# Linear layer with per-sequence LoRA, bias and residual

A Trainium2 kernel in raw Bass, and a series of changes to it. Each change is traced through the code, then its result is given.

The kernel adds a linear layer, its bias and a per-sequence LoRA term to `x`, working on 64 tiles of 128 rows, two sequences to a tile. The identity is added into the weight's diagonal on GpSimd, so the residual comes out of the same matmul; weights, tiles and adapters are turned in 32×32 blocks on VectorE and split into a high part (ScalarE copy) and a low part (VectorE subtract) for three float32r passes. TensorE accumulates base and `h` columns in PSUM, turns `h`, and adds the LoRA product; VectorE adds the bias into `result`, which the sync engine stores. The SBUF buffers that DMA refills for each tile, `x_raw`, `a_raw` and `b_raw`, have two slots chosen by `b`, while `x_turned` and `a_turned` have one. Explicit semaphores, most of them counted by tile or panel, order the engines against each other, and a prologue prepares the weights and the first tiles.

## The reference

~~~python
import numpy as np
import jax
import jax.numpy as jnp
def _softmax(x, axis=-1):
    return jax.nn.softmax(x, axis=axis)
def _gelu(x):
    return jax.nn.gelu(x, approximate=True)
def _silu(x):
    return jax.nn.silu(x)
def _sigmoid(x):
    return jax.nn.sigmoid(x)
def _layernorm(x, axis=-1, eps=1e-05):
    m = jnp.mean(x, axis=axis, keepdims=True)
    v = jnp.var(x, axis=axis, keepdims=True)
    return (x - m) / jnp.sqrt(v + eps)
def _scatter_add(tgt, idx, src, axis=0):
    return tgt.at[idx].add(src)
def _segment_sum(src, seg, n):
    return jax.ops.segment_sum(src, seg, n)
kernel_name = 'mk_cond_resid_d1_seqx_r4_be2393'
def setup_inputs(seed: int=0):
    np.random.seed(seed)
    _w = jnp.asarray
    def _rec_inputs():
        import jax
        import jax.numpy as jnp
        _rk = jax.random.key(seed)
        x = -0.000125 + 0.9999 * jax.random.normal(jax.random.fold_in(_rk, 1), (128, 64, 1024), jnp.float32)
        _lenS = 64 - jax.random.randint(jax.random.fold_in(_rk, 7), (128,), 0, max(1, 64 // 4) + 1, jnp.int32)
        _lenS2 = 64 - jax.random.randint(jax.random.fold_in(_rk, 8), (128,), 0, max(1, 64 // 4) + 1, jnp.int32)
        itok_B_6_15 = jax.random.randint(jax.random.fold_in(_rk, 11), (128,), 6, 16, jnp.int32)
        return (x, itok_B_6_15)
    x, itok_B_6_15 = _rec_inputs()
    def _L0_cond_setup():
        import jax, jax.numpy as jnp
        import numpy as np
        B, S, D_IN, D_OUT = (4, 512, 1024, 1024)
        RANK, MAX_LORAS = (16, 32)
        key = jax.random.key(seed)
        ks = jax.random.split(key, 6)
        x = jax.random.normal(ks[0], (B, S, D_IN), dtype=jnp.float32)
        adapter_ids = jax.random.randint(ks[1], (B,), 0, MAX_LORAS)
        base_weight = jax.random.normal(ks[2], (D_OUT, D_IN), dtype=jnp.float32) * D_IN ** (-0.5)
        base_bias = jax.random.normal(ks[3], (D_OUT,), dtype=jnp.float32) * 0.01
        lora_A_w = jax.random.normal(ks[4], (MAX_LORAS, RANK, D_IN), dtype=jnp.float32) * D_IN ** (-0.5)
        lora_B_w = jax.random.normal(ks[5], (MAX_LORAS, D_OUT, RANK), dtype=jnp.float32) * RANK ** (-0.5)
        return {'x': x, 'adapter_ids': adapter_ids, 'base_weight': base_weight, 'base_bias': base_bias, 'lora_A_w': lora_A_w, 'lora_B_w': lora_B_w}
    _L0_cond_all = _L0_cond_setup()
    _L0_cond_in = {k: v for k, v in _L0_cond_all.items() if k in ('base_weight', 'base_bias', 'lora_A_w', 'lora_B_w')}
    del _L0_cond_all
    return {'x': x, 'itok_B_6_15': itok_B_6_15, 'L0_cond_base_weight': _L0_cond_in['base_weight'], 'L0_cond_base_bias': _L0_cond_in['base_bias'], 'L0_cond_lora_A_w': _L0_cond_in['lora_A_w'], 'L0_cond_lora_B_w': _L0_cond_in['lora_B_w']}
def reference(x, itok_B_6_15, L0_cond_base_weight, L0_cond_base_bias, L0_cond_lora_A_w, L0_cond_lora_B_w):
    import jax
    import jax.numpy as jnp
    def _L0_cond_ref(x, adapter_ids, base_weight, base_bias, lora_A_w, lora_B_w):
        import jax, jax.numpy as jnp
        import numpy as np
        B, S, D_IN, D_OUT = (4, 512, 1024, 1024)
        RANK, MAX_LORAS = (16, 32)
        result = jnp.einsum('bsd,od->bso', x, base_weight) + base_bias
        A = lora_A_w[adapter_ids]
        Bw = lora_B_w[adapter_ids]
        h = jnp.einsum('bsd,brd->bsr', x, A)
        lora_out = jnp.einsum('bsr,bor->bso', h, Bw)
        result = result + lora_out
        return result.astype(x.dtype)
    x = x + _L0_cond_ref(x, itok_B_6_15, L0_cond_base_weight, L0_cond_base_bias, L0_cond_lora_A_w, L0_cond_lora_B_w)
    return x
_drawn_inputs = setup_inputs
def setup_inputs(seed=0):
    import zlib
    import numpy as np
    out = dict(_drawn_inputs(seed))
    spreads = {}
    factors = {'L0_cond_base_bias': 8.0}
    for name, (base, spread) in spreads.items():
        noise = np.random.default_rng([zlib.crc32(name.encode()), seed]).standard_normal(out[name].shape)
        drawn = base * np.exp(spread * noise) if base else spread * noise
        out[name] = jnp.asarray(drawn.astype(out[name].dtype))
    for name, factor in factors.items():
        out[name] = (out[name] * factor).astype(out[name].dtype)
    return out
~~~

## The kernel

This version passes the check below.

~~~python
from contextlib import ExitStack
import concourse.bass as bass
from concourse import mybir
P = 128
Q = 32
GROUP = 256
ALU = mybir.AluOpType
F32 = mybir.dt.float32
F32R = mybir.dt.float32r
I32 = mybir.dt.int32
def lora_residual(nc, x, ids, weight, bias, lora_a, lora_b, out):
    NSEQ, S, D = x.shape
    DOUT = weight.shape[0]
    NADAPT, R, _ = lora_a.shape
    NQ = P // Q
    DQ = D // NQ
    KT = DQ // Q
    SPT = P // S
    TILES = NSEQ // SPT
    XB = P // Q
    NG = DOUT // GROUP
    PPG = GROUP // P
    NW = DOUT // P
    OPT = DOUT // Q
    SIDE = DOUT - GROUP
    COLS = DOUT + 2 * Q
    assert SPT * R == Q and TILES % 2 == 0 and D == DOUT and OPT == Q and NG == 4
    def at(o):
        return o if o < SIDE else o + Q
    A_AT = (SIDE, SIDE + Q + GROUP)
    PIECES = [
        [(0, 2 * GROUP, 0, 0), (2 * GROUP, GROUP, 2 * GROUP, 0), (SIDE, GROUP + Q, SIDE, Q)],
        [(0, 2 * GROUP, 0, 0), (2 * GROUP, GROUP, 2 * GROUP, 0), (SIDE + Q, GROUP + Q, SIDE, 0)],
    ]
    H_AT = (0, GROUP)
    OUT_N = (2 * GROUP, GROUP, GROUP)
    GROUP_ORDER = [0, NG - 1, 1, 2]
    PANEL_ORDER = [PPG * g + i for g in GROUP_ORDER for i in range(PPG)]
    x_rows = x.rearrange("n s d -> (n s) d")
    out_rows = out.rearrange("n s d -> (n s) d")
    with ExitStack() as ctx:
        def sb(name, shape, dt=F32):
            return ctx.enter_context(nc.sbuf_tensor(name, shape, dt))
        def psum(name, shape):
            return ctx.enter_context(nc.psum_tensor(name, shape, F32))
        def sem(name):
            return ctx.enter_context(nc.semaphore(name))
        w_raw = sb("w_raw", [P, NW, XB, DQ])
        w_turned = sb("w_turned", [P, 2, KT, P])
        w_high = sb("w_high", [P, KT, COLS], F32R)
        w_low = sb("w_low", [P, KT, COLS], F32R)
        x_raw = sb("x_raw", [P, 2, XB, DQ])
        x_turned = sb("x_turned", [P, KT, P])
        x_split = sb("x_split", [P, 2, 2, KT, P], F32R)
        a_raw = sb("a_raw", [P, 2, SPT, R * D // P])
        a_turned = sb("a_turned", [P, KT, Q])
        b_raw = sb("b_raw", [Q, 2, SPT, OPT * R])
        b_turned = sb("b_turned", [Q, DOUT])
        b_moving = sb("b_moving", [P, DOUT], F32R)
        h_split = sb("h_split", [P, 3, Q], F32R)
        h_stat = sb("h_stat", [P, P], F32R)
        ident = sb("ident", [P, P])
        ident32 = sb("ident32", [P, Q])
        bias_all = sb("bias_all", [P, DOUT])
        result = sb("result", [P, 2, DOUT])
        ids_in = sb("ids_in", [1, NSEQ], I32)
        ids_f = sb("ids_f", [1, NSEQ])
        ids_neg = sb("ids_neg", [1, NSEQ])
        ids_ok = sb("ids_ok", [1, NSEQ], I32)
        acc = [[psum(f"acc{b}{n}", [P, 2 * GROUP]) for n in range(3)] for b in range(2)]
        h_turned = psum("h_turned", [P, 2 * GROUP])
        ids_landed = sem("ids_landed")
        bias_landed = sem("bias_landed")
        w_landed = [sem(f"w_landed{g}") for g in range(NG)]
        x_landed = [sem(f"x_landed{b}") for b in range(2)]
        a_landed = [sem(f"a_landed{b}") for b in range(2)]
        b_landed = [sem(f"b_landed{b}") for b in range(2)]
        stored = [sem(f"stored{b}") for b in range(2)]
        zeroed = sem("zeroed")
        h_zeroed = sem("h_zeroed")
        ident_ready = sem("ident_ready")
        ids_step = sem("ids_step")
        w_plus_i = sem("w_plus_i")
        w_is_turned = sem("w_is_turned")
        w_high_ready = sem("w_high_ready")
        w_ready = sem("w_ready")
        x_is_turned = sem("x_is_turned")
        x_high_ready = sem("x_high_ready")
        x_ready = sem("x_ready")
        a_is_turned = sem("a_is_turned")
        a_high_ready = sem("a_high_ready")
        a_ready = sem("a_ready")
        b_is_turned = sem("b_is_turned")
        b_high_ready = sem("b_high_ready")
        b_ready = sem("b_ready")
        h_done = sem("h_done")
        h_high_ready = sem("h_high_ready")
        h_split_ready = sem("h_split_ready")
        h_is_turned = sem("h_is_turned")
        h_stat_ready = sem("h_stat_ready")
        base_done = sem("base_done")
        lora_done = sem("lora_done")
        result_ready = sem("result_ready")
        def from_tile(first, t):
            return not isinstance(t, int) or t >= first
        def steps(eng, one_step):
            with eng.Fori(1, TILES // 2 - 1) as pair:
                one_step(2 * pair, 0, pair, True, True)
                one_step(2 * pair + 1, 1, pair, True, True)
            one_step(TILES - 2, 0, TILES // 2 - 1, False, True)
            one_step(TILES - 1, 1, TILES // 2 - 1, False, False)
        block = ctx.enter_context(nc.Block())
        def load_w(eng, g):
            for q in range(NQ):
                eng.dma_start(
                    w_raw[Q * q:Q * q + Q, PPG * g:PPG * g + PPG].rearrange("p i k c -> p (i k) c"),
                    weight[GROUP * g:GROUP * g + GROUP, DQ * q:DQ * q + DQ].rearrange("(k p) c -> p k c", p=Q),
                ).then_inc(w_landed[g], 16)
        @block.sync
        def _(sp):
            def adapters(t):
                return [sp.value_load(ids_ok[0:1, bass.ds(SPT * t + s, 1)], min_val=0, max_val=NADAPT - 1)
                        for s in range(SPT)]
            def load_x(t, b):
                if from_tile(2, t):
                    sp.wait_ge(x_is_turned, t - 1)
                for q in range(NQ):
                    sp.dma_start(
                        x_raw[Q * q:Q * q + Q, b],
                        x_rows[bass.ds(P * t, P), DQ * q:DQ * q + DQ].rearrange("(k p) c -> p k c", p=Q),
                    ).then_inc(x_landed[b], 16)
            def load_a(t, b):
                chosen = adapters(t)
                if from_tile(2, t):
                    sp.wait_ge(a_is_turned, t - 1)
                for s in range(SPT):
                    sp.dma_start(
                        a_raw[:, b, s, :],
                        lora_a[bass.ds(chosen[s], 1)].rearrange("a r (v c) -> (a v) r c", c=R * D // P),
                    ).then_inc(a_landed[b], 16)
            def load_b(t, b):
                chosen = adapters(t)
                if from_tile(2, t):
                    sp.wait_ge(b_is_turned, t - 1)
                for s in range(SPT):
                    sp.dma_start(
                        b_raw[:, b, s, :],
                        lora_b[bass.ds(chosen[s], 1)].rearrange("a (p o) r -> (a p) (o r)", p=Q),
                    ).then_inc(b_landed[b], 16)
            def store(t, b):
                sp.wait_ge(result_ready, t + 1)
                sp.dma_start(out_rows[bass.ds(P * t, P), :], result[:, b, :]).then_inc(stored[b], 16)
            sp.dma_start(ids_in[:, :], ids.rearrange("(a n) -> a n", a=1)).then_inc(ids_landed, 16)
            load_x(0, 0)
            load_x(1, 1)
            sp.wait_ge(ids_step, 4)
            load_a(0, 0)
            load_a(1, 1)
            load_w(sp, GROUP_ORDER[2])
            load_w(sp, GROUP_ORDER[3])
            load_b(0, 0)
            load_b(1, 1)
            sp.dma_start(bias_all[:, :], bias.rearrange("(a n) -> a n", a=1).to_broadcast([P, DOUT])
                         ).then_inc(bias_landed, 16)
            load_x(2, 0)
            load_x(3, 1)
            load_a(2, 0)
            load_a(3, 1)
            load_b(2, 0)
            store(0, 0)
            def step(t, b, pair, two_more, one_more):
                if two_more:
                    load_x(t + 2, b)
                    load_a(t + 2, b)
                if one_more:
                    load_b(t + 1, 1 - b)
                store(t - 1, 1 - b)
            steps(sp, step)
            store(TILES - 1, 1)
            for b in range(2):
                sp.wait_ge(stored[b], 16 * (TILES // 2))
        @block.gpsimd
        def _(pool):
            for tile in (ident, ident32):
                nc.gpsimd.memset(tile[:, :], 0.0).then_inc(zeroed, 1)
            nc.gpsimd.memset(h_split[:, :, :].bitcast(F32), 0.0).then_inc(h_zeroed, 1)
            pool.wait_ge(zeroed, 2)
            for q in range(NQ):
                nc.gpsimd.affine_select(out=ident32[:, :], in_=ident32[:, :], compare_op=ALU.not_equal,
                                        fill=1.0, base=-Q * q, pattern=[[-1, Q]],
                                        channel_multiplier=1).then_inc(ident_ready, 1)
                pool.wait_ge(ident_ready, q + 1)
            nc.gpsimd.affine_select(out=ident[:, :], in_=ident[:, :], compare_op=ALU.not_equal, fill=1.0,
                                    base=0, pattern=[[-1, P]], channel_multiplier=1).then_inc(ident_ready, 1)
            pool.wait_ge(ident_ready, NQ + 1)
            for n, i in enumerate(PANEL_ORDER):
                if n % PPG == 0:
                    if n > 0:
                        pool.wait_ge(w_plus_i, XB * n)
                    pool.wait_ge(w_landed[i // PPG], 16 * NQ)
                q, c = P * i // DQ, P * i % DQ
                for k in range(XB):
                    diagonal = w_raw[Q * q:Q * q + Q, i, k, c + Q * k:c + Q * k + Q]
                    nc.gpsimd.tensor_tensor(diagonal, diagonal, ident32[Q * q:Q * q + Q, :],
                                            ALU.add).then_inc(w_plus_i, 1)
        @block.scalar
        def _(act):
            def high_x(t, b):
                act.wait_ge(x_is_turned, t + 1)
                if from_tile(2, t):
                    act.wait_ge(base_done, t - 1)
                nc.scalar.copy(x_split[:, b, 0], x_turned[:, :, :]).then_inc(x_high_ready, 1)
            def high_a(t, b):
                act.wait_ge(a_is_turned, t + 1)
                if from_tile(2, t):
                    act.wait_ge(base_done, t - 1)
                nc.scalar.copy(w_high[:, :, A_AT[b]:A_AT[b] + Q], a_turned[:, :, :]).then_inc(a_high_ready, 1)
            def high_b(t):
                act.wait_ge(b_is_turned, t + 1)
                if from_tile(1, t):
                    act.wait_ge(lora_done, t)
                nc.scalar.copy(b_moving[0:Q, :], b_turned[:, :])
                nc.scalar.copy(b_moving[Q:2 * Q, :], b_turned[:, :]).then_inc(b_high_ready, 1)
            def copy_h(t):
                act.wait_ge(h_is_turned, t + 1)
                nc.scalar.copy(h_stat[0:3 * Q, :], h_turned[0:3 * Q, 0:P]).then_inc(h_stat_ready, 1)
            def high_w(n):
                i = PANEL_ORDER[n]
                act.wait_ge(w_is_turned, n + 1)
                nc.scalar.copy(w_high[:, :, at(P * i):at(P * i) + P], w_turned[:, n % 2]).then_inc(w_high_ready, 1)
            load_w(act, GROUP_ORDER[0])
            load_w(act, GROUP_ORDER[1])
            high_x(0, 0)
            high_w(0)
            high_w(1)
            high_x(1, 1)
            high_a(0, 0)
            high_a(1, 1)
            for n in range(2, NW):
                high_w(n)
            copy_h(0)
            high_b(0)
            high_x(2, 0)
            high_a(2, 0)
            high_b(1)
            def step(t, b, pair, two_more, one_more):
                if one_more:
                    high_x(t + 1, 1 - b)
                    high_a(t + 1, 1 - b)
                copy_h(t - 1)
                high_b(t)
            steps(act, step)
            copy_h(TILES - 1)
        @block.tensor
        def _(pe):
            PASSES = ((0, w_high), (0, w_low), (1, w_high))
            def turn_h(t):
                pe.wait_ge(h_split_ready, t + 1)
                nc.tensor.transpose(h_turned[0:3 * Q, 0:P],
                                    h_split[:, :, :].bitcast(F32).rearrange("p a c -> p (a c)"),
                                    ident[:, :]).then_inc(h_is_turned, 1)
            def lora(t, b):
                pe.wait_ge(h_stat_ready, t + 1)
                pe.wait_ge(b_ready, t + 1)
                for n, (_, _, first, begin) in enumerate(PIECES[b]):
                    mm = nc.tensor.matmul(acc[b][n][:, begin:begin + OUT_N[n]], h_stat[0:3 * Q, :],
                                          b_moving[0:3 * Q, first:first + OUT_N[n]],
                                          start=False, stop=True, skip_group_check=True)
                mm.then_inc(lora_done, 1)
            def group(g, t):
                n = {0: 0, 1: 0, 2: 1, 3: 2}[g]
                col, width = (PIECES[t][2][0:2] if g == NG - 1 else (GROUP * g, GROUP))
                begin = GROUP * (g % 2) if n == 0 else 0
                for k in range(KT):
                    for part, w in PASSES:
                        mm = nc.tensor.matmul(acc[t][n][:, begin:begin + width], x_split[:, t, part, k, :],
                                              w[:, k, col:col + width],
                                              start=(begin == 0 and k == 0 and part == 0 and w is w_high),
                                              stop=False, skip_group_check=True)
                return mm
            pe.wait_ge(w_ready, PPG)
            for t in range(2):
                pe.wait_ge(x_ready, t + 1)
                group(GROUP_ORDER[0], t)
            pe.wait_ge(w_ready, 2 * PPG)
            for t in range(2):
                pe.wait_ge(a_ready, t + 1)
                group(GROUP_ORDER[1], t).then_inc(h_done, 1)
            pe.wait_ge(w_ready, 3 * PPG)
            group(GROUP_ORDER[2], 0)
            group(GROUP_ORDER[2], 1)
            pe.wait_ge(ident_ready, NQ + 1)
            turn_h(0)
            pe.wait_ge(w_ready, 4 * PPG)
            group(GROUP_ORDER[3], 0).then_inc(base_done, 1)
            lora(0, 0)
            group(GROUP_ORDER[3], 1).then_inc(base_done, 1)
            def step(t, b, pair, two_more, one_more):
                pe.wait_ge(x_ready, t + 1)
                pe.wait_ge(a_ready, t + 1)
                pe.wait_ge(result_ready, t - 1)
                for k in range(KT):
                    for part, w in PASSES:
                        for n, (col, width, _, _) in enumerate(PIECES[b]):
                            mm = nc.tensor.matmul(acc[b][n][:, 0:width], x_split[:, b, part, k, :],
                                                  w[:, k, col:col + width],
                                                  start=(k == 0 and part == 0 and w is w_high),
                                                  stop=False, skip_group_check=True)
                    if k == KT - 1:
                        mm.then_inc(base_done, 1)
                    if k == 2:
                        turn_h(t - 1)
                    if k == 4:
                        lora(t - 1, 1 - b)
            steps(pe, step)
            turn_h(TILES - 1)
            lora(TILES - 1, 1)
        @block.vector
        def _(dve):
            def turn_x(t, b, landed):
                dve.wait_ge(x_landed[b], 16 * NQ * landed)
                if from_tile(1, t):
                    dve.wait_ge(x_ready, t)
                nc.vector.transpose(
                    x_turned[:, :, :].rearrange("p j (k c) -> p k j c", c=Q),
                    x_raw[:, b].rearrange("p k (j c) -> p k j c", c=Q),
                ).then_inc(x_is_turned, 1)
            def low_x(t, b):
                dve.wait_ge(x_high_ready, t + 1)
                nc.vector.tensor_tensor(x_split[:, b, 1], x_turned[:, :, :], x_split[:, b, 0].bitcast(F32),
                                        ALU.subtract).then_inc(x_ready, 1)
            def turn_a(t, b, landed):
                dve.wait_ge(a_landed[b], 16 * SPT * landed)
                if from_tile(1, t):
                    dve.wait_ge(a_ready, t)
                turned = a_turned[:, :, :].rearrange("p (u j) (s r) -> p s j u r", u=Q // R, s=SPT)
                for s in range(SPT):
                    ins = nc.vector.transpose(turned[:, s], a_raw[:, b, s, :])
                ins.then_inc(a_is_turned, 1)
            def low_a(t, b):
                dve.wait_ge(a_high_ready, t + 1)
                cols = slice(A_AT[b], A_AT[b] + Q)
                nc.vector.tensor_tensor(w_low[:, :, cols], a_turned[:, :, :], w_high[:, :, cols].bitcast(F32),
                                        ALU.subtract).then_inc(a_ready, 1)
            def split_h(t, b):
                dve.wait_ge(h_done if isinstance(t, int) and t < 2 else base_done, t + 1)
                if from_tile(1, t):
                    dve.wait_ge(h_is_turned, t)
                def own(s):
                    own_h = acc[b][2][S * s:S * s + S, H_AT[b] + R * s:H_AT[b] + R * s + R]
                    return own_h, h_split[S * s:S * s + S, :, R * s:R * s + R]
                for s in range(SPT):
                    own_h, parts = own(s)
                    for part in (0, 2):
                        nc.vector.tensor_copy(parts[:, part, :], own_h).then_inc(h_high_ready, 1)
                dve.wait_ge(h_high_ready, 2 * SPT * (t + 1))
                for s in range(SPT):
                    own_h, parts = own(s)
                    ins = nc.vector.tensor_tensor(parts[:, 1, :], own_h, parts[:, 0, :].bitcast(F32), ALU.subtract)
                ins.then_inc(h_split_ready, 1)
            def turn_b(t, b, landed):
                dve.wait_ge(b_landed[b], 16 * SPT * landed)
                if from_tile(1, t):
                    dve.wait_ge(b_ready, t)
                nc.vector.transpose(
                    b_turned[:, :].rearrange("p (c o) -> p o c", c=Q),
                    b_raw[:, b].rearrange("p s (o r) -> p o s r", r=R),
                ).then_inc(b_is_turned, 1)
            def low_b(t):
                dve.wait_ge(b_high_ready, t + 1)
                nc.vector.tensor_tensor(b_moving[2 * Q:3 * Q, :], b_turned[:, :], b_moving[0:Q, :].bitcast(F32),
                                        ALU.subtract).then_inc(b_ready, 1)
            def finish(t, b, landed):
                dve.wait_ge(lora_done, t + 1)
                if from_tile(2, t):
                    dve.wait_ge(stored[b], 16 * landed)
                for n, (_, _, first, begin) in enumerate(PIECES[b]):
                    cols = slice(first, first + OUT_N[n])
                    ins = nc.vector.tensor_tensor(result[:, b, cols], acc[b][n][:, begin:begin + OUT_N[n]],
                                                  bias_all[:, cols], ALU.add)
                ins.then_inc(result_ready, 1)
            def turn_w(n):
                i = PANEL_ORDER[n]
                dve.wait_ge(w_plus_i, XB * (n + 1))
                if n >= 2:
                    dve.wait_ge(w_ready, n - 1)
                nc.vector.transpose(
                    w_turned[:, n % 2].rearrange("p j (k c) -> p k j c", c=Q),
                    w_raw[:, i].rearrange("p k (j c) -> p k j c", c=Q),
                ).then_inc(w_is_turned, 1)
            def low_w(n):
                i = PANEL_ORDER[n]
                dve.wait_ge(w_high_ready, n + 1)
                cols = slice(at(P * i), at(P * i) + P)
                nc.vector.tensor_tensor(w_low[:, :, cols], w_turned[:, n % 2], w_high[:, :, cols].bitcast(F32),
                                        ALU.subtract).then_inc(w_ready, 1)
            turn_x(0, 0, 1)
            dve.wait_ge(ids_landed, 16)
            nc.vector.tensor_copy(ids_f[:, :], ids_in[:, :]).then_inc(ids_step, 1)
            dve.wait_ge(ids_step, 1)
            nc.vector.tensor_scalar(ids_neg[:, :], ids_f[:, :], 0.0, float(NADAPT), ALU.is_lt, ALU.mult).then_inc(ids_step, 1)
            dve.wait_ge(ids_step, 2)
            nc.vector.tensor_tensor(ids_f[:, :], ids_f[:, :], ids_neg[:, :], ALU.add).then_inc(ids_step, 1)
            dve.wait_ge(ids_step, 3)
            nc.vector.tensor_scalar(ids_ok[:, :], ids_f[:, :], 0.0, float(NADAPT - 1), ALU.max, ALU.min).then_inc(ids_step, 1)
            low_x(0, 0)
            turn_w(0)
            turn_w(1)
            low_w(0)
            low_w(1)
            turn_x(1, 1, 1)
            turn_a(0, 0, 1)
            low_x(1, 1)
            low_a(0, 0)
            turn_a(1, 1, 1)
            low_a(1, 1)
            for n in range(2, NW):
                turn_w(n)
                low_w(n)
            dve.wait_ge(h_zeroed, 1)
            split_h(0, 0)
            turn_b(0, 0, 1)
            low_b(0)
            turn_x(2, 0, 2)
            turn_a(2, 0, 2)
            low_x(2, 0)
            low_a(2, 0)
            dve.wait_ge(bias_landed, 16)
            finish(0, 0, 0)
            turn_b(1, 1, 1)
            low_b(1)
            def step(t, b, pair, two_more, one_more):
                split_h(t - 1, 1 - b)
                if one_more:
                    turn_x(t + 1, 1 - b, pair + 1 + b)
                    turn_a(t + 1, 1 - b, pair + 1 + b)
                    low_x(t + 1, 1 - b)
                    low_a(t + 1, 1 - b)
                finish(t - 1, 1 - b, pair - 1 + b)
                turn_b(t, b, pair + 1)
                low_b(t)
            steps(dve, step)
            split_h(TILES - 1, 1)
            finish(TILES - 1, 1, TILES // 2 - 1)
_INS = ["x", "itok_B_6_15", "L0_cond_base_weight", "L0_cond_base_bias", "L0_cond_lora_A_w", "L0_cond_lora_B_w"]
def kernel(**inputs):
    import numpy as np
    import concourse.bacc as bacc
    from concourse.bass_utils import run_bass_kernel_spmd
    nc = bacc.Bacc("TRN2", target_bir_lowering=False, num_devices=1)
    arrays, args = {}, []
    for name in _INS:
        a = np.ascontiguousarray(inputs[name])
        arrays[f"in_{name}"] = a
        args.append(nc.dram_tensor(f"in_{name}", a.shape, mybir.dt.from_np(a.dtype), kind="ExternalInput").ap())
    shape = arrays["in_x"].shape
    args.append(nc.dram_tensor("out", shape, F32, kind="ExternalOutput").ap())
    lora_residual(nc, *args)
    ran = run_bass_kernel_spmd(nc, [arrays], core_ids=[0])
    return ran.results[0]["out"]
~~~

## The check

Each version is built for the chip and then run in the instruction-level simulator with its race detector on. The run must end, and the outputs must be finite and agree with the reference within bounds. A version can fail by a data race (a PSUM bank conflict among them), a semaphore race, a deadlock, NaN or inf, wrong values, a read of memory that it has not written, or a refusal by the build. The simulator fills memory that was never written with NaN and refuses most reads of bytes that still belong to an earlier tile.

## Change 1, to the kernel above

~~~diff
--- before.py
+++ after.py
@@ -52,7 +52,7 @@
         x_raw = sb("x_raw", [P, 2, XB, DQ])
         x_turned = sb("x_turned", [P, KT, P])
         x_split = sb("x_split", [P, 2, 2, KT, P], F32R)
-        a_raw = sb("a_raw", [P, 2, SPT, R * D // P])
+        a_raw = sb("a_raw", [P, 2, DQ])
         a_turned = sb("a_turned", [P, KT, Q])
         b_raw = sb("b_raw", [Q, 2, SPT, OPT * R])
         b_turned = sb("b_turned", [Q, DOUT])
@@ -134,10 +134,11 @@
                 if from_tile(2, t):
                     sp.wait_ge(a_is_turned, t - 1)
                 for s in range(SPT):
-                    sp.dma_start(
-                        a_raw[:, b, s, :],
-                        lora_a[bass.ds(chosen[s], 1)].rearrange("a r (v c) -> (a v) r c", c=R * D // P),
-                    ).then_inc(a_landed[b], 16)
+                    for q in range(NQ):
+                        sp.dma_start(
+                            a_raw[Q * q + R * s:Q * q + R * s + R, b, :],
+                            lora_a[bass.ds(chosen[s], 1), :, DQ * q:DQ * q + DQ].rearrange("a r c -> (a r) c"),
+                        ).then_inc(a_landed[b], 16)
             def load_b(t, b):
                 chosen = adapters(t)
                 if from_tile(2, t):
@@ -150,8 +151,8 @@
             def store(t, b):
                 sp.wait_ge(result_ready, t + 1)
                 sp.dma_start(out_rows[bass.ds(P * t, P), :], result[:, b, :]).then_inc(stored[b], 16)
+            load_x(0, 0)
             sp.dma_start(ids_in[:, :], ids.rearrange("(a n) -> a n", a=1)).then_inc(ids_landed, 16)
-            load_x(0, 0)
             load_x(1, 1)
             sp.wait_ge(ids_step, 4)
             load_a(0, 0)
@@ -330,13 +331,11 @@
                 nc.vector.tensor_tensor(x_split[:, b, 1], x_turned[:, :, :], x_split[:, b, 0].bitcast(F32),
                                         ALU.subtract).then_inc(x_ready, 1)
             def turn_a(t, b, landed):
-                dve.wait_ge(a_landed[b], 16 * SPT * landed)
+                dve.wait_ge(a_landed[b], 16 * NQ * SPT * landed)
                 if from_tile(1, t):
                     dve.wait_ge(a_ready, t)
-                turned = a_turned[:, :, :].rearrange("p (u j) (s r) -> p s j u r", u=Q // R, s=SPT)
-                for s in range(SPT):
-                    ins = nc.vector.transpose(turned[:, s], a_raw[:, b, s, :])
-                ins.then_inc(a_is_turned, 1)
+                nc.vector.transpose(a_turned[:, :, :].rearrange("p j c -> p (j c)"),
+                                    a_raw[:, b, :]).then_inc(a_is_turned, 1)
             def low_a(t, b):
                 dve.wait_ge(a_high_ready, t + 1)
                 cols = slice(A_AT[b], A_AT[b] + Q)
~~~

The change stores `a_raw` as `[P, 2, DQ]`, fills it with `NQ` DMAs per adapter, turns it with one transpose, and issues `load_x(0, 0)` before the `ids_in` load. Two things are to be checked: whether the new transpose puts each adapter element at the `a_turned` position that matches `x_turned`, and whether the `a_landed` count awaited in `turn_a` equals the increments of all its loads.

For sequence `s` and quarter `q`, the new DMA puts A_s[r, 256q + c] at partition 32q + 16s + r, column c of slot `b`. The transpose turns each 32×32 block, so column block j sends that element, with c = 32j + c', to partition 32q + c', column 32j + 16s + r. Viewed as `[P, KT, Q]` that is `a_turned[32q + c', j, 16s + r]`. `turn_x` leaves x[row, 256q + 32j + c'] at partition 32q + c', index j. Both operands therefore hold the same contraction index at each (partition, j).

One `load_a` issues 2 × 4 = 8 DMAs of 16 each, 128 in all, and `turn_a` waits for `16 * NQ * SPT * landed` = 128 · `landed`. Tile 2 passes `landed` 2 and waits for 256, exactly two loads of slot 0. Before refilling, SP waits `a_is_turned` ≥ t − 1, which includes tile t − 2, so no later load can lend its increments to an earlier wait. The moved `load_x(0, 0)` has no wait, and VectorE still awaits `ids_landed` before reading `ids_in`.

Verdict: it passes the check.

Result: the version passed the check.

## Change 2, to the kernel above

~~~diff
--- before.py
+++ after.py
@@ -320,7 +320,7 @@
             def turn_x(t, b, landed):
                 dve.wait_ge(x_landed[b], 16 * NQ * landed)
                 if from_tile(1, t):
-                    dve.wait_ge(x_ready, t)
+                    dve.wait_ge(x_high_ready, t)
                 nc.vector.transpose(
                     x_turned[:, :, :].rearrange("p j (k c) -> p k j c", c=Q),
                     x_raw[:, b].rearrange("p k (j c) -> p k j c", c=Q),
~~~

The change makes `turn_x` wait on `x_high_ready` instead of `x_ready` before it overwrites `x_turned`. Two things are to be checked: whether the read of `x_turned` by the previous tile's `low_x` is ordered before that overwrite, and whether the count awaited on `x_high_ready` covers the read of `x_turned` by the previous tile's `high_x`.

`low_x(0, 0)` is followed on VectorE by `turn_w(0)`, `turn_w(1)`, `low_w(0)` and `low_w(1)`, then `turn_x(1, 1, 1)`. `low_w(1)` waits for `w_high_ready` ≥ 2; `high_w(1)` posts that after `w_is_turned` ≥ 2, which `turn_w(1)` posts on completion. The Trainium skill's PSUM page calls VectorE's queue strict FIFO, so `low_x(0, 0)`, queued ahead of `turn_w(1)`, has finished reading.

Every later `turn_x` has a `split_h` between it and the previous `low_x`. `split_h(0, 0)` issues four copies and waits `h_high_ready` ≥ 4 before `turn_x(2, 0, 2)`. In step t, `split_h(t - 1, 1 - b)` waits for 4t, counting four copies queued behind `low_x(t)`. Each overwrite is thus ordered after the subtract.

`high_x` increments `x_high_ready` once per tile, when its copy out of `x_turned` completes. `turn_x(t)` waits for t, which covers tiles 0 to t − 1. `low_x(t - 1)` has already waited for the same count, so the new wait closes no circle.

Verdict: it passes the check.

Result: the version passed the check.

## Change 3, to the kernel above

~~~diff
--- before.py
+++ after.py
@@ -134,10 +134,11 @@
                 if from_tile(2, t):
                     sp.wait_ge(a_is_turned, t - 1)
                 for s in range(SPT):
-                    sp.dma_start(
-                        a_raw[:, b, s, :],
-                        lora_a[bass.ds(chosen[s], 1)].rearrange("a r (v c) -> (a v) r c", c=R * D // P),
-                    ).then_inc(a_landed[b], 16)
+                    for q in range(NQ):
+                        sp.dma_start(
+                            a_raw[Q * q + R * s:Q * q + R * s + R, b, :],
+                            lora_a[bass.ds(chosen[s], 1), :, DQ * q:DQ * q + DQ].rearrange("a r c -> (a r) c"),
+                        ).then_inc(a_landed[b], 16)
             def load_b(t, b):
                 chosen = adapters(t)
                 if from_tile(2, t):
~~~

The change loads each adapter into `a_raw` with `NQ` DMAs, one per column quarter, and leaves the declaration of `a_raw` and `turn_a` as they were. Two things are to be checked: whether the `a_landed` count awaited in `turn_a` covers every DMA that fills the buffer, and whether the element order that `turn_a` reads from `a_raw` is the order that `load_a` writes.

`load_a(0, 0)` now issues 2 × 4 = 8 DMAs, each with `.then_inc(a_landed[b], 16)`, so the slot's semaphore climbs to 128. `turn_a(0, 0, 1)` still waits for `16 * SPT * landed` = 32. SP puts no wait between the eight, so they are in flight together. The Trainium skill's DMA page says completion is not FIFO per issuing engine, and that DMAs sharing a semaphore fill each other's counts.

The count 32 can therefore be met by the loads of s = 0, q = 0 and 1, or just as well by s = 1, q = 2 and 3. Each covers 16 partitions, while the transposes read all 128. The wait on `a_landed[0]` does not say which rows are there, and a chip could read stale ones.

The order is a second fault. Row 32q + 16s + r now holds 256 columns of adapter s, while `turn_a` takes `a_raw[:, b, s, :]` as adapter s alone with the half-row index u in the partitions, so half the elements change places. The wait comes before any output is compared, so the semaphore fault is met first.

Verdict: it fails with a semaphore race.

Result: the version failed with a semaphore race.

~~~text
SemaphoreRace: DVE (I-1489) waits for semaphore $108 a_landed0 >= 32, which can be met by SP (I-84) (incremented it to 16), SP (I-89) (incremented it to 32) and also by SP (I-114) (incremented it to 112), SP (I-119) (incremented it to 128): on hardware the wait may pass after either.
~~~

## Change 4, on top of change 1

~~~diff
--- before.py
+++ after.py
@@ -52,7 +52,7 @@
         x_raw = sb("x_raw", [P, 2, XB, DQ])
         x_turned = sb("x_turned", [P, KT, P])
         x_split = sb("x_split", [P, 2, 2, KT, P], F32R)
-        a_raw = sb("a_raw", [P, 2, DQ])
+        a_raw = sb("a_raw", [P, 2, SPT, R * D // P])
         a_turned = sb("a_turned", [P, KT, Q])
         b_raw = sb("b_raw", [Q, 2, SPT, OPT * R])
         b_turned = sb("b_turned", [Q, DOUT])
~~~

The change declares `a_raw` as `[P, 2, SPT, R * D // P]` again, while `load_a` and `turn_a` keep indexing it as `a_raw[..., b, :]`. Two things are to be checked: whether the DMAs and the transpose accept operands whose free dimensions are split differently on the two sides, and whether each `a_raw[:, b, :]` covers the same bytes in the same order as with `DQ`.

`a_raw[:, b, :]` is now `[128, 2, 128]`; each DMA pairs `[16, 2, 128]` with a source of `[16, 256]`, and the transpose pairs `[128, 2, 128]` with an output of `[128, 256]`. Leaving out trailing dimensions is ordinary here: `x_raw[Q * q:Q * q + Q, b]` does it. Differing splits are ordinary too: the kernel printed at the top loads `a_raw[:, b, s, :]`, `[128, 128]`, from a source of (8, 16, 128), and transposes it into `turned[:, s]`, `[128, 4, 2, 16]`. Element counts agree in every pair, 4,096 per DMA and 256 per partition for the transpose.

Slot `b` starts at element 256b under both declarations, since 2 × 128 = 256. Element (s', c) lies at 256b + 128s' + c, which is column 128s' + c of the `DQ` form. The run is contiguous, with no gap between the halves. The split at 128 is a multiple of 32, so no 32×32 block straddles it. The tensor's size stays 512 floats per partition. Increments remain 128 per load against `16 * NQ * SPT * landed`.

Verdict: it passes the check.

Result: the version passed the check.
